# A change to a kernel

A Trainium2 kernel in raw Bass. Each change is traced through the code before it is run; then its result is given, and at the end why.

## The inputs

The reference program's inputs, by name, type and shape:

~~~text
x: float32 [16, 64, 256]
ctx_2048: float32 [16, 64, 256]
g_xattn: float32 [1]
g_ffn: float32 [1]
L0_xattn_ln_w: float32 [256]
L0_xattn_ln_b: float32 [256]
L0_xattn_wq: float32 [2048, 256]
L0_xattn_wq_scale: float32 []
L0_xattn_q_in_scale: float32 [256]
L0_xattn_wqx: float32 [2048, 256]
L0_xattn_wqx_scale: float32 []
L0_xattn_qx_in_scale: float32 [256]
L0_xattn_wk: float32 [1024, 256]
L0_xattn_wk_scale: float32 []
L0_xattn_k_in_scale: float32 [256]
L0_xattn_wv: float32 [1024, 256]
L0_xattn_wv_scale: float32 []
L0_xattn_v_in_scale: float32 [256]
L0_xattn_w_kv_x: float32 [2048, 256]
L0_xattn_qln_w: float32 [128]
L0_xattn_qln_b: float32 [128]
L0_xattn_kln_w: float32 [128]
L0_xattn_kln_b: float32 [128]
L0_xattn_qxln_w: float32 [128]
L0_xattn_qxln_b: float32 [128]
L0_xattn_kxln_w: float32 [128]
L0_xattn_kxln_b: float32 [128]
L0_xattn_wproj: float32 [256, 4096]
L0_xattn_proj_w_scale: float32 []
L0_xattn_proj_in_scale: float32 []
L0_xattn_proj_smooth: float32 [4096]
L0_ffn_router_w: float32 [16, 256]
L0_ffn_router_bias: float32 [16]
L0_ffn_Wu: float32 [16, 256, 128]
L0_ffn_Wg: float32 [16, 256, 128]
L0_ffn_Wd: float32 [16, 128, 256]
L0_ffn_Su: float32 [1, 256, 256]
L0_ffn_Sg: float32 [1, 256, 256]
L0_ffn_Sd: float32 [1, 256, 256]
~~~

## The kernel

This version passes the check below. Parts that the changes do not touch are left out, as marked.

~~~python
from contextlib import ExitStack
import numpy as np
import concourse.bass as bass
from concourse import mybir
F32 = mybir.dt.float32
F16 = mybir.dt.float16
BF16 = mybir.dt.bfloat16
U16 = mybir.dt.uint16
U32 = mybir.dt.uint32
ALU = mybir.AluOpType
ACT = mybir.ActivationFunctionType
AX = mybir.AxisListType
P = 128
NB, S, H = 16, 64, 256
TOK = NB * S
NT = TOK // P
HC = H // P
D = 128
NH, G = 16, 8
NE, TOPK, FE = 16, 2, 128
NSH = 2
NX = NE + NSH
EPS = 1e-5
FP8_MAX = 448.0
SCORE_SCALE = 1.0 / float(np.sqrt(D))
WKV_SCALE = 64.0
WF_SCALE = 16.0
NROW = 3 * NE + 1
COL = {}
# ... lines 30 to 36 left out
NCOL = _n
BANKS = [("k", 0), ("q", 0), ("q", 1), ("v", 0),
# ... lines 39 to 41 left out
XORDER = ("k", "q", "v", "qx")
FOLDS = [(kind, b, c) for group in (BANKS[0:4], BANKS[4:8], BANKS[8:12], BANKS[12:16])
         for kind, b in group for c in range(2)]
NFOLD = len(FOLDS) // 4
ON_PE = [0]
for _kind, _b, _c in FOLDS:
    ON_PE.append(ON_PE[-1] + (_kind != "vx"))
def ge(eng, sem, value):
    if isinstance(value, int) and value <= 0:
        return
    eng.wait_ge(sem, value)
def live(n, back):
    return not isinstance(n, int) or 0 <= n - back < 4 * NT
def run_steps(eng, step, between={}):
    for c in range(4):
        step(0, c)
    with eng.Fori(1, NT - 1) as t:
        for c in range(4):
            step(t, c)
    for n in range(4 * (NT - 1), 4 * NT + 4):
        between.get(n, lambda: None)()
        step(n // 4, n % 4)
def build(nc, x, cols, rowc, ident, cen, sel, ctxT, wkvN, wqN, wkN, wvN, wqxN, wpT, rwT, wffn, out):
    ctx = ExitStack()
    with ctx:
        def sb(name, shape, dt):
            return ctx.enter_context(nc.sbuf_tensor(name, shape, dt))
        def bank(name):
            return ctx.enter_context(nc.psum_tensor(name, [P, 512], F32))
        def sem(name):
            return ctx.enter_context(nc.semaphore(name))
        NU = 4
        NHT = NT // 2
        XW = 4 * HC * P
        proj_ps = [bank("proj_ps0"), bank("proj_ps1")]
        headT_ps = bank("headT_ps")
        probT_ps = bank("probT_ps")
        score_ps = bank("score_ps")
        pv_ps = [bank("pv_ps0"), bank("pv_ps1")]
        out_ps = bank("out_ps")
        wide_ps = [score_ps, out_ps, pv_ps[0], pv_ps[1]]
        xs = sb("xs", [P, NT * H], F32)
        colv = sb("colv", [P, NCOL], F32)
        rowv = sb("rowv", [P, 2 * NE], F32)
        idf = sb("idf", [P, P], F32)
        cenf = sb("cenf", [P, P], F32)
        cenb = sb("cenb", [P, P], BF16)
        idb0 = sb("idb0", [P, P], BF16)
        arena = sb("arena", [P, 32768], F16)
        xq = arena[:, 0:NT * XW]
        NW = {"k": G * D, "q": NH * D, "v": G * D, "qx": NH * D}
        whi, wlo, o = {}, {}, NT * XW
        for part in (whi, wlo):
            for kind in XORDER:
                part[kind] = arena[:, o:o + HC * NW[kind]].rearrange("p (c o) -> p c o", c=HC)
                o += HC * NW[kind]
        ctxh = sb("ctxh", [P, HC, TOK], F16)
        ctxl = sb("ctxl", [P, HC, TOK], F16)
        wkvh = sb("wkvh", [P, HC, 2 * G * D], F16)
        wkvl = sb("wkvl", [P, HC, 2 * G * D], F16)
        XHf = arena[:, 0:8192]
        XLf = arena[:, 8192:16384]
        wp = sb("wp_sb", [P, 2 * NH, H], BF16)
        rot = sb("rot", [P, 6, 512], F32)
        raw = [[rot[:, 3 * i + b, :] for b in range(3)] for i in range(2)]
        xn = rot[:, 0:4, :].rearrange("p a b -> p (a b)")
        xT = sb("xT", [P, HC, TOK], F32)
        xin = sb("xin", [P, XW], BF16)
        xpr = sb("xpr", [P, XW], F32)
        xn2 = [xpr[:, :], rot[:, 3:5, :].rearrange("p a b -> p (a b)")]
        qT = sb("qT", [P, 2, 8, P], F32)
        kT = sb("kT", [P, 2, 4, P], F32)
        vf = sb("vf", [P, 2, 512], F32)
        vh = sb("vh", [P, NU, 512], F16)
        vl16 = sb("vl16", [P, NU, 512], F16)
        wkv_stage = sb("wkv_stage", [P, 4096], F32)
        reg1 = sb("reg1", [P, 2048], F32)
        reg2 = sb("reg2", [P, 2048], F32)
        prob = [reg1[:, 512 * i:512 * i + 512] for i in range(2)]
        probn = [reg1[:, 1024 + 512 * i:1536 + 512 * i] for i in range(2)]
        ctx_st = reg2[:, :]
        probT = [reg2[:, 512 * i:512 * i + 512].bitcast(F16) for i in range(2)]
        catq = [reg2[:, 1024 + 512 * i:1536 + 512 * i].bitcast(BF16) for i in range(2)]
        wkv_st = wkv_stage[:, :]
        wpf = wp[:, :, :].rearrange("p h o -> p (h o)")
        wraw = {"q": wpf[:, 0:4096], "qx": wpf[:, 4096:8192],
                "k": kT[:, :, :, :].rearrange("p a h t -> p (a h t)").bitcast(BF16),
                "v": qT[:, 0, :, :].rearrange("p h t -> p (h t)").bitcast(BF16)}
        wraw = {k: a.rearrange("p (h i) -> p h i", i=H) for k, a in wraw.items()}
        wraw["kx"] = wkv_stage[:, 0:2048].rearrange("p (h i) -> p h i", i=H)
        vx_st = wkv_stage[:, 2048:4096].rearrange("p (c o) -> p c o", c=HC)
        yv = sb("yv", [P, 1024], BF16)
        ya = sb("ya", [P, 1024], BF16)
        ym = sb("ym", [P, 1024], F16)
        ys = sb("ys", [P, 1024], F16)
        mx = sb("mx", [P, 8], F32)
        sm = sb("sm", [P, 8], F32)
        rinv = sb("rinv", [P, 2, 8], F32)
        NLH = 12
        st = sb("st", [P, NLH, 6], F32)
        vw = sb("vw", [P, 3, NLH], F32)
        va = sb("va", [P, NLH], F32)
        vl = sb("vl", [P, NLH], F32)
        r0 = sb("r0", [P, NLH], F32)
        nw = sb("nw", [P, 2, NLH], F32)
        cw = sb("cw", [P, NLH], F32)
        sinv = sb("sinv", [P, 4 * HC], F32)
        smi = sb("smi", [P, 2 * NH], F32)
        epsc = sb("epsc", [P, 2, NLH], F32)
        lnW = sb("lnW", [P, 2, NLH], F32)
        lnI = sb("lnI", [P, 2, NLH], F32)
        newt = sb("newt", [P, 2, NLH], F32)
        th = sb("th", [P, 2], F32)
        gate = sb("gate", [P, 3], F32)
        tst = sb("tst", [P, NT, 6], F32)
        tmv = sb("tmv", [P, NT, 2], F32)
        tw = sb("tw", [P, 8, NT], F32)
        tn = sb("tn", [P, 2, NT], F32)
        NS = 4
        zh = XHf[:, 0:2048].rearrange("p (c t) -> p c t", c=HC)
        zl = XHf[:, 2048:4096].rearrange("p (c t) -> p c t", c=HC)
        zT = XLf[:, 0:4096].bitcast(F32).rearrange("p (c t) -> p c t", c=HC)
        WE = 3 * H
        wst = [XLf[:, 4096 + 2 * WE * i:4096 + 2 * WE * (i + 1)].bitcast(F32) for i in range(2)]
        weh, wel = [[a[:, :, :].rearrange("p c o -> p (c o)")[:, WE * i:WE * (i + 1)] for i in range(NS)]
                    for a in (wkvh, wkvl)]
        hs = [wkv_stage[:, 512 * i:512 + 512 * i] for i in range(2)]
        ht = [wkv_stage[:, 1024 + 512 * i:1536 + 512 * i] for i in range(2)]
        hf = [XHf[:, 4096 + 1024 * i:5120 + 1024 * i].bitcast(F32) for i in range(2)]
        hh = [XHf[:, 6144 + 512 * i:6656 + 512 * i] for i in range(NS)]
        hl = [reg1[:, 256 * i:256 * i + 256].bitcast(F16) for i in range(NS)]
        yo = [wkv_stage[:, 2048 + 256 * i:2304 + 256 * i] for i in range(NT)]
        tail = arena[:, 16384:20480].bitcast(F32)
        sel_sb = tail[0:NROW, 0:NX * P // 2].bitcast(BF16).rearrange("p (e m) -> p e m", e=NX)
        combT = tail[0:NROW, 1152:1664].bitcast(BF16)
        idb = tail[:, 1664:1728].bitcast(BF16)
        rws = tail[:, 1728:1760].rearrange("p (c e) -> p c e", c=HC)
        NTE = NT * NE
        ctxhf, ctxlf = [a[:, :, :].rearrange("p c t -> p (c t)").bitcast(F32) for a in (ctxh, ctxl)]
        rt = [ctxhf[:, NTE * i:NTE * (i + 1)].rearrange("p (t e) -> p t e", t=NT) for i in range(8)]
        m8 = ctxlf[:, 0:64].rearrange("p (t k) -> p t k", t=NT)
        i8 = ctxlf[:, 64:128].bitcast(U32).rearrange("p (t k) -> p t k", t=NT)
        i8f = ctxlf[:, 128:192].rearrange("p (t k) -> p t k", t=NT)
        rs8 = ctxlf[:, 192:216].rearrange("p (a t) -> p a t", a=3)
        cbt = ctxlf[:, 256:256 + NT * 32].bitcast(BF16).rearrange("p (t e) -> p t e", t=NT)
        def fold_bank(j):
            return (headT_ps, probT_ps, pv_ps[0], pv_ps[1])[j % 2 + (2 if j >= NFOLD else 0)]
        def fold_source(j):
            kind, b, c = FOLDS[j]
            o = slice(512 * b, 512 * b + 512)
            if kind == "vx":
                return vx_st[:, c, o], WKV_SCALE, [w[:, c, G * D + 512 * b:G * D + 512 * b + 512] for w in (wkvh, wkvl)]
            if kind == "kx":
                return fold_bank(j)[:, :], WKV_SCALE, [w[:, c, o] for w in (wkvh, wkvl)]
            return fold_bank(j)[:, :], col("in_" + kind, c), [w[kind][:, c, o] for w in (whi, wlo)]
        def col(name, c=0):
            a = COL[name][0] + c
            return colv[:, a:a + 1]
        ld_x = [sem("ld_x0"), sem("ld_x1")]
        ld_cols = sem("ld_cols")
        ld_small = sem("ld_small")
        ld_ctx = sem("ld_ctx")
        ld_wkv = sem("ld_wkv")
        cen_done = sem("cen_done")
        fold_done = sem("fold_done")
        fold_hi = sem("fold_hi")
        fold_lo = sem("fold_lo")
        ld_w = {k: sem("ld_w" + k) for k in ("k", "q", "v", "qx")}
        ld_wp = sem("ld_wp")
        ld_tail = sem("ld_tail")
        prep_done = sem("prep_done")
        tanh_done = sem("tanh_done")
        ln_in = sem("ln_in")
        ln_mid = sem("ln_mid")
        ln_root = sem("ln_root")
        dchain = sem("dchain")
        xn_done = sem("xn_done")
        xT_done = sem("xT_done")
        xT_evac = sem("xT_evac")
        xin_done = sem("xin_done")
        xclip_done = sem("xclip_done")
        xabs_done = sem("xabs_done")
        xmag_done = sem("xmag_done")
        xbig_done = sem("xbig_done")
        xgrid_done = sem("xgrid_done")
        ctx_hi = sem("ctx_hi")
        ctx_ready = sem("ctx_ready")
# ... lines 229 to 293 left out
        def _(sp):
# ... lines 295 to 304 left out
            def load(e, n, par):
                ge(sp, we_lo, n - 1)
                ge(sp, we_hi, n - 1)
                sp.dma_start(wst[par], wffn[bass.ds(e, 1), :, :].rearrange("a p n -> p (a n)")
                             if not isinstance(e, int) else wffn[e, :, :]).then_inc(we_ld[par], 16)
            load(0, 0, 0)
# ... lines 311 to 322 left out
        def _(gp):
            for k, w in (("k", wkN), ("q", wqN), ("v", wvN), ("qx", wqxN)):
                gp.dma_start(wraw[k].rearrange("p h i -> p (h i)"), w).then_inc(ld_w[k], 16)
            def load_output_weights():
                gp.wait_ge(fold_done, ON_PE[4 * NFOLD])
                gp.dma_start(wp[:, :, :], wpT.rearrange("(h p) o -> p h o", p=P)).then_inc(ld_wp, 16)
            def inputs_over_scale(T):
                gp.wait_ge(xT_evac, 4)
                ge(gp, xgrid_done, T)
                gp.tensor_tensor(xin[:, :].rearrange("p (j c t) -> p j c t", j=4, c=HC),
                                 xT[:, :, bass.ds(T * P, P)].unsqueeze(1).to_broadcast([P, 4, HC, P]),
                                 sinv[:, :].rearrange("p (j c) -> p j c", j=4).unsqueeze(3)
                                 .to_broadcast([P, 4, HC, P]), ALU.mult).then_inc(xin_done, 1)
            def context_low():
                gp.wait_ge(ctx_hi, 1)
                gp.tensor_tensor(ctxl[:, :, :].rearrange("p c t -> p (c t)"), ctx_st,
                                 ctxh[:, :, :].rearrange("p c t -> p (c t)"), ALU.subtract)\
                  .then_inc(ctx_ready, 1)
            gp.wait_ge(prep_done, 1)
            def chained(sem, ins, count):
                ins.then_inc(sem, 1)
                gp.wait_ge(sem, count)
            def variance(n, x):
                gp.wait_ge(bn_done, n + 1)
                ge(gp, coef_done, n)
                gp.tensor_tensor(vw[:, 0, :], st[:, :, 2], st[:, :, 5], ALU.add)
                chained(achain, gp.tensor_tensor(vw[:, 1, :], st[:, :, 1], st[:, :, 1], ALU.mult), 3 * n + 1)
                gp.tensor_tensor(vw[:, 0, :], vw[:, 0, :], epsc[:, x, :], ALU.add)
                chained(achain, gp.tensor_scalar(vw[:, 2, :], vw[:, 1, :], float(D), None, ALU.mult), 3 * n + 2)
                gp.tensor_tensor(va[:, :], vw[:, 2, :], vw[:, 0, :], ALU.add).then_inc(var_done, 1)
                gp.wait_ge(var_done, n + 1)
                gp.tensor_tensor(vw[:, 1, :], va[:, :], newt[:, 0, :], ALU.mult).then_inc(achain, 1)
            def coefficients(n):
                gp.wait_ge(achain, 3 * n + 3)
                gp.wait_ge(root_done, n + 1)
                chained(nchain, gp.tensor_tensor(nw[:, 0, :], vw[:, 1, :], r0[:, :], ALU.mult), 3 * n + 1)
                chained(nchain, gp.tensor_tensor(nw[:, 1, :], nw[:, 0, :], r0[:, :], ALU.mult), 3 * n + 2)
                chained(nchain, gp.tensor_tensor(nw[:, 0, :], nw[:, 1, :], newt[:, 1, :], ALU.add), 3 * n + 3)
                ge(gp, norm0_done, n)
                ge(gp, norm1_done, n)
                ge(gp, norm2_done, n)
                gp.tensor_tensor(cw[:, :], nw[:, 0, :], r0[:, :], ALU.mult).then_inc(coef_done, 1)
            def norm_bank(n, c, i):
                r = raw[c % 2][i].rearrange("p (h d) -> p h d", d=D)
                gp.wait_ge(coef_done, n + 1)
                gp.tensor_tensor(r, r, cw[:, 4 * i:4 * i + 4].unsqueeze(2).to_broadcast([P, 4, D]), ALU.mult)\
                  .then_inc((norm0_done, norm1_done, norm2_done)[i], 1)
            def values_low(t, c):
                n = NU * t + c
                gp.wait_ge(v_hi, n + 1)
                gp.tensor_tensor(vl16[:, c, :], vf[:, c % 2, :], vh[:, c, :], ALU.subtract).then_inc(v_lo, 1)
            def normalise(w, s):
                gp.wait_ge(rinv_done, w + 1)
                ge(gp, probT_done, w - 1)
                gp.tensor_tensor(probn[s].rearrange("p (g t) -> p g t", t=S),
                                 prob[s].rearrange("p (g t) -> p g t", t=S),
                                 rinv[:, s, :].unsqueeze(2).to_broadcast([P, 8, S]),
                                 ALU.mult).then_inc(probn_done, 1)
            def step(t, c):
                n = NU * t + c
                proj, attend = live(n, 0), live(n, 2)
                if attend:
                    normalise(n - 2, c % 2)
                if proj:
                    variance(n, c // 2)
                    coefficients(n)
                    norm_bank(n, c, 1)
                    norm_bank(n, c, 2)
                    values_low(t, c)
                if c == 0 and live(n, -NU):
                    inputs_over_scale(t + 1)
                if isinstance(n, int) and n == 0:
                    context_low()
                if isinstance(n, int) and n == 2:
                    load_output_weights()
            def load_tail():
                gp.wait_ge(proj_done, 4 * NU * NT)
                gp.dma_start(tail[0:NROW, 0:NX * P // 2].bitcast(BF16), sel).then_inc(ld_tail, 16)
                gp.dma_start(rws, rwT.rearrange("(c p) e -> p c e", p=P)).then_inc(ld_tail, 16)
            run_steps(gp, step, {NU * NT: load_tail})
            def low(n, j):
                gp.wait_ge(hid_hi, n + 1)
                ge(gp, down_done, n - 3)
                gp.tensor_tensor(hl[j % 4], hf[j % 2], hh[j % 4], ALU.subtract).then_inc(hid_lo, 1)
            for n in range(4):
                low(n, n)
# ... lines 409 to 412 left out
        def _(act):
# ... lines 414 to 421 left out
            def root(n, src, mid, dst):
                act.wait_ge(ln_in, n + 1)
                act.activation(mid, src, ACT.Ln).then_inc(ln_mid, 1)
                act.wait_ge(ln_mid, n + 1)
                act.activation(dst, mid, ACT.Exp, scale=-0.5).then_inc(ln_root, 1)
# ... lines 427 to 432 left out
            def fold_high(j):
                if FOLDS[j][0] == "vx":
                    act.wait_ge(ld_wkv, 16)
                else:
                    act.wait_ge(fold_done, ON_PE[j + 1])
                src, scale, (dst, _) = fold_source(j)
                act.activation(dst, src, ACT.Copy, scale=scale).then_inc(fold_hi, 1)
            for j in range(2):
                fold_high(j)
            for k in range(4):
                half, c = k // HC, k % HC
                act.wait_ge(xT_done, k + 1)
                act.activation(xT[:, c, half * 512:half * 512 + 512], wide_ps[k][:, :], ACT.Identity,
                               scale=col("lnw", c), bias=col("lnb", c)).then_inc(xT_evac, 1)
            for j in range(2, NFOLD):
                fold_high(j)
            def evacuate(n, c, i):
                act.wait_ge(proj_done, 4 * n + i + 1)
                ge(act, headT_done, 3 * (n - 2) + i + 1)
                act.activation(raw[c % 2][i], proj_ps[i % 2][:, :], ACT.Copy).then_inc(proj_evac, 1)
            def values_high(t, c):
                n = NU * t + c
                act.wait_ge(proj_done, 4 * n + 4)
                ge(act, v_lo, n - 1)
                scale = col("s_v") if c < 2 else 1.0 / WKV_SCALE
                act.activation(vf[:, c % 2, :], proj_ps[1][:, :], ACT.Copy, scale=scale).then_inc(v_full, 1)
                act.wait_ge(v_full, n + 1)
                ge(act, pv_done, n - 3)
                act.activation(vh[:, c, :], vf[:, c % 2, :], ACT.Copy).then_inc(v_hi, 1)
            def roots(n):
                act.wait_ge(var_done, n + 1)
                act.activation(vl[:, :], va[:, :], ACT.Ln).then_inc(log_done, 1)
                act.wait_ge(log_done, n + 1)
                act.activation(r0[:, :], vl[:, :], ACT.Exp, scale=-0.5).then_inc(root_done, 1)
            def norm_bank0(n, c):
                act.wait_ge(coef_done, n + 1)
                for h in range(4):
                    r = raw[c % 2][0][:, h * D:(h + 1) * D]
                    ins = act.activation(r, r, ACT.Copy, scale=cw[:, h:h + 1])
                ins.then_inc(norm0_done, 1)
            def heads_out(n, c, i):
                kind, b = BANKS[4 * c + i]
                act.wait_ge(headT_done, 3 * n + i + 1)
                ge(act, score_done, n - 1)
                if isinstance(n, int) and n == 0 and i == 0:
                    act.wait_ge(fold_done, 2 * NFOLD)
                if kind in ("q", "qx"):
                    dst = qT[:, c % 2, 4 * (b % 2):4 * (b % 2) + 4, :]
                else:
                    dst = kT[:, c % 2, :, :]
                act.activation(dst, headT_ps[:, :].rearrange("p (h t) -> p h t", h=4), ACT.Identity,
                               scale=col(kind + "w"), bias=col(kind + "b")).then_inc(headT_evac, 1)
            def expo(w, s):
                act.wait_ge(sub_done, w + 1)
                act.activation(prob[s], prob[s], ACT.Exp, scale=SCORE_SCALE).then_inc(exp_done, 1)
            def prob_high(w, s):
                act.wait_ge(probT_done, w + 1)
                ge(act, pv_done, w - 1)
                act.activation(probT[s][:, 0:512], probT_ps[:, :], ACT.Copy).then_inc(prob_hi, 1)
            def step(t, c):
                n, before = NU * t + c, (c - 1) % NU
                proj, heads, attend = live(n, 0), live(n, 1), live(n, 2)
                if proj:
                    evacuate(n, c, 0)
                if heads:
                    norm_bank0(n - 1, before)
                if proj:
                    evacuate(n, c, 1)
                if attend:
                    expo(n - 2, c % 2)
                if proj:
                    evacuate(n, c, 2)
                if heads:
                    heads_out(n - 1, before, 0)
                if proj:
                    values_high(t, c)
                if heads:
# ... lines 510 to 512 left out
                if heads:
                    heads_out(n - 1, before, 2)
                if proj:
                    roots(n)
                if isinstance(n, int) and n < 3:
                    for j in range(NFOLD * (n + 1), NFOLD * (n + 2)):
                        fold_high(j)
            def z_out(half, c):
                act.wait_ge(z_done, HC * half + c + 1)
                dst = slice(half * 512, half * 512 + 512)
                act.activation(zh[:, c, dst], z_ps[half][c][:, :], ACT.Copy)
                act.activation(zT[:, c, dst], z_ps[half][c][:, :], ACT.Copy).then_inc(z_evac, 1)
            def router_exp(half):
                act.wait_ge(rexp_in, half + 1)
                ex = rt[2][:, NHT * half:NHT * half + NHT, :]
                act.activation(ex, ex, ACT.Exp).then_inc(rexp_done, 1)
            def row_root(half):
                r = slice(NHT * half, NHT * half + NHT)
                root(2 + half, tw[:, 0, r], tw[:, 1, r], tw[:, 2, r])
            def split_hi(n, j):
                act.wait_ge(we_ld[j % 2], 16 * (n // 2 + 1) if isinstance(n, int) else 8 * (n - j % 2) + 16)
                ge(act, down_done, n - 3)
                act.activation(weh[j], wst[j % 2], ACT.Copy, scale=WF_SCALE).then_inc(we_hi, 1)
# ... lines 536 to 540 left out
            def silu(n, j):
                act.wait_ge(up_done, n + 1)
                ge(act, prod_done, n - 1)
                act.activation(hs[j % 2], ups[j % 2][0][:, :], ACT.Silu, scale=1.0 / WF_SCALE)\
                   .then_inc(silu_done, 1)
            def hidden_hi(n, j):
                act.wait_ge(hid_done, n + 1)
                ge(act, down_done, n - 3)
                act.activation(hh[j], hf[j % 2], ACT.Copy).then_inc(hid_hi, 1)
            def expert(n, j, ahead=True):
                silu(n, j)
                if ahead:
                    split_hi(n + 3, (j + 3) % 4)
                hidden_hi(n, j)
            between = {2: lambda: z_out(1, 0), 4: lambda: z_out(1, 1), 6: lambda: router_exp(1)}
            for n in range(8):
                expert(n, n % 4)
                between.get(n, lambda: None)()
            with act.Fori(2, NX // 2 - 1) as i:
                for j in range(4):
# ... lines 561 to 564 left out
        def _(pe):
            def fold(j):
                kind, b, c = FOLDS[j]
                if kind == "vx":
                    return
                ge(pe, fold_lo, j - 1)
                pe.wait_ge(ld_wkv if kind == "kx" else ld_w[kind], 16)
                m = cenf if kind == "kx" else idb0 if kind == "v" else cenb
                for h in range(4):
                    mm = pe.matmul(fold_bank(j)[:, h * D:(h + 1) * D],
                                   wraw[kind][:, 4 * b + h, c * P:c * P + P], m[:, :], start=True, stop=True)
                mm.then_inc(fold_done, 1)
# ... lines 577 to 588 left out
            def project(t, c, i):
# ... lines 590 to 595 left out
                ps = proj_ps[i % 2][:, :]
                first = isinstance(t, int) and t == 0
                if first:
                    pe.wait_ge(fold_lo, FOLDS.index((kind, b, 1)) + 1)
                k = 0
                if kind in ("kx", "vx"):
# ... lines 602 to 604 left out
                    for a, w in ((ctxh, wkvh), (ctxh, wkvl), (ctxl, wkvh)):
                        for ch in range(HC):
                            lhs = a[:, ch, bass.ds(t * P, P)]
                            mm = pe.matmul(ps, lhs, w[:, ch, o:o + 512], start=(k == 0), stop=(k == 5))
                            k += 1
                else:
                    j = XORDER.index(kind)
                    pe.wait_ge(xgrid_done, t + 1)
                    for ch in range(HC):
                        lhs = xq[:, bass.ds(t * XW + (j * HC + ch) * P, P)]
                        for w in (whi, wlo):
                            mm = pe.matmul(ps, lhs, w[kind][:, ch, 512 * b:512 * b + 512],
# ... lines 617 to 619 left out
            def head_transposes(n, c, i):
                pe.wait_ge((norm0_done, norm1_done, norm2_done)[i], n + 1)
                ge(pe, headT_evac, 3 * n + i)
                for h in range(4):
                    if i > 0:
                        dst = headT_ps[:, :].rearrange("p (g b h s) -> p g b h s", g=2, b=2, h=2)\
                            [:, h // 2, :, h % 2, :]
                    else:
                        dst = headT_ps[:, h * P:(h + 1) * P]
                    mm = pe.transpose(dst, raw[c % 2][i][:, h * D:(h + 1) * D], idf[:, :])
                mm.then_inc(headT_done, 1)
            def scores(w, s):
                pe.wait_ge(headT_evac, 3 * w + 3)
                ge(pe, sub_done, w)
                for g in range(4):
                    for b in range(2):
                        mm = pe.matmul(score_ps[:, (2 * g + b) * S:(2 * g + b + 1) * S], qT[:, s, 2 * g + b, :],
                                       kT[:, s, g, b * S:(b + 1) * S], start=True, stop=True)
                mm.then_inc(score_done, 1)
            def prob_transposes(w, s):
                pe.wait_ge(probn_done, w + 1)
                ge(pe, prob_lo, w)
                for g in range(4):
                    mm = pe.transpose(probT_ps[:, g * P:(g + 1) * P], probn[s][:, g * P:(g + 1) * P], idf[:, :])
                mm.then_inc(probT_done, 1)
            def values(w, u):
                pe.wait_ge(prob_lo, w + 1)
                pe.wait_ge(v_lo, w + 1)
                if isinstance(w, int) and w == 0:
                    pe.wait_ge(fold_lo, 4 * NFOLD)
                ge(pe, y_done, w)
                pT = probT[u % 2]
# ... lines 652 to 661 left out
            def output(w, u, tile):
                pe.wait_ge(catq_done, w + 1)
                if u == 0:
                    ge(pe, res_done, tile)
                for h in range(8):
                    mm = pe.matmul(out_ps[:, 0:H], catq[u % 2][:, h * P:(h + 1) * P], wp[:, 8 * u + h, :],
                                   start=(u == 0 and h == 0), stop=(u == NU - 1 and h == 7))
                mm.then_inc(op_done, 1)
            def z_transposes(half, c):
                pe.wait_ge(xn_done, 3 + half)
                if half == 0 and c == 0:
                    pe.wait_ge(proj_evac, 3 * NU * NT)
                    pe.wait_ge(v_full, NU * NT)
                if half == 1 and c == 0:
                    pe.wait_ge(res_done, NT)
                if half == 1:
# ... lines 678 to 682 left out
            def router(half):
                pe.wait_ge(z_evac, HC * (half + 1))
                if half == 0:
                    pe.wait_ge(ld_tail, 32)
                for j in range(NHT):
                    t = NHT * half + j
                    for c in range(HC):
                        mm = pe.matmul(logit_ps[half][:, j * NE:(j + 1) * NE], zT[:, c, t * P:(t + 1) * P],
                                       rws[:, c, :], start=(c == 0), stop=(c == HC - 1))
                mm.then_inc(logit_done, 1)
            def step(t, c):
                n, before = NU * t + c, (c - 1) % NU
                proj, heads, attend = live(n, 0), live(n, 1), live(n, 2)
                if proj:
                    project(t, c, 0)
                if attend:
                    scores(n - 2, c % 2)
                if isinstance(n, int) and n == NU * NT + 1:
                    router(0)
                if proj:
                    project(t, c, 1)
                if live(n, 3):
                    values(n - 3, (c - 3) % NU)
                if live(n, 4) and proj:
                    output(n - 4, c, t - 1)
                if proj:
                    project(t, c, 2)
                if heads:
                    head_transposes(n - 1, before, 0)
                if live(n, 4) and not proj:
                    output(n - 4, c, t - 1)
                if proj:
                    project(t, c, 3)
                if heads:
# ... lines 717 to 719 left out
                if heads:
                    head_transposes(n - 1, before, 2)
                if isinstance(n, int) and n < 3:
                    for j in range(NFOLD * (n + 1), NFOLD * (n + 2)):
                        fold(j)
                if isinstance(n, int) and n == NU - 1:
                    pe.wait_ge(ld_wp, 16)
            for j in range(2, NFOLD):
                fold(j)
            pe.wait_ge(xT_evac, 4)
            def comb_transposes(half):
                pe.wait_ge(comb_done, half + 1)
                cps = combT_ps[half][:, :].bitcast(BF16)
                for j in range(NHT):
                    mm = pe.transpose(cps[0:NROW, j * P:(j + 1) * P], cbt[:, NHT * half + j, 0:NROW], idb)
                mm.then_inc(combT_done, 1)
# ... lines 736 to 749 left out
            def first_up():
                pe.wait_ge(zl_done, 2)
                up(0, 0, 0, 0)
            run_steps(pe, step, {NU * NT: lambda: [z_transposes(0, c) for c in range(HC)],
                                 NU * NT + 3: lambda: [first_up(), comb_transposes(0)]})
            def combine(n, e, half):
                ge(pe, hid_done, n)
                pe.matmul(comb_ps[:, :], sel_sb[:, e, :] if isinstance(e, int)
                          else sel_sb[:, bass.ds(e, 1), :].rearrange("p a m -> p (a m)"),
                          combT[:, half * 512:half * 512 + 512], start=True, stop=True).then_inc(comb_rows, 1)
            def down(n, j, first, last):
                pe.wait_ge(hid_lo, n + 1)
                for i in range(4):
                    ps = pv_ps[i // 2][:, (i % 2) * H:(i % 2) * H + H]
                    ti = slice(i * P, i * P + P)
                    for k, (a, w) in enumerate(((hh, weh), (hl, weh), (hh, wel))):
                        mm = pe.matmul(ps, a[j][:, ti], w[j][:, 2 * H:3 * H],
                                       start=(first and i % 2 == 0 and k == 0), stop=(last and k == 2),
                                       skip_group_check=True)
                mm.then_inc(down_done, 1)
            def expert(n, j):
                m = n + 2
                if m < 2 * NX:
                    up(m, m % NX, m % 4, m // NX)
                if n + 1 < 2 * NX:
                    combine(n + 1, (n + 1) % NX, (n + 1) // NX)
                if n == NX:
                    pe.wait_ge(y_ready, 4)
                down(n, n % 4, n % NX == 0, n % NX == NX - 1)
# ... lines 779 to 782 left out
            for n in range(8):
                between.get(n, lambda: None)()
                expert(n, n % 4)
            with pe.Fori(2, 4) as i:
# ... lines 787 to 791 left out
            comb_transposes(1)
            for n in range(16, 20):
                if n == NX - 1:
                    pe.wait_ge(combT_evac, 2)
                expert(n, n % 4)
            with pe.Fori(5, 8) as i:
                for j in range(4):
                    up(4 * i + j + 2, 4 * i + (j + 2 - NX), (j + 2) % 4, 1)
                    combine(4 * i + j + 1, 4 * i + (j + 1 - NX), 1)
                    down(4 * i + j, j, False, False)
            for n in range(32, 36):
                expert(n, n % 4)
        @block.vector
        def _(ve):
            links = [0]
            def link(ins):
                links[0] += 1
                ins.then_inc(dchain, 1)
                ve.wait_ge(dchain, links[0])
            def newton(r, v, a, b):
                link(ve.tensor_tensor(a, v, r, ALU.mult))
                link(ve.tensor_tensor(b, a, r, ALU.mult))
                link(ve.tensor_scalar(a, b, -0.5, 1.5, ALU.mult, ALU.add))
                link(ve.tensor_tensor(r, r, a, ALU.mult))
            def row_stats(t0, t1, loads=None):
                for t in range(t0, t1):
                    if loads and t % NHT == 0:
                        ve.wait_ge(loads[t // NHT], 16)
                    ins = ve.bn_stats(tst[:, t, :], xs[:, t * H:(t + 1) * H])
                link(ins)
                for t in range(t0, t1):
                    ins = ve.bn_aggr(tmv[:, t, :], tst[:, t, :])
                link(ins)
            ve.wait_ge(ld_cols, 16)
            a0, b0 = COL["in_k"][0], COL["in_qx"][1]
            ve.reciprocal(sinv[:, :], colv[:, a0:b0])
            a0, b0 = COL["smooth"]
            ve.reciprocal(smi[:, :], colv[:, a0:b0])
            for x, h0, h1, scale in ((0, 0, 4, "s_k"), (0, 4, NLH, "s_q"), (1, 4, NLH, "s_qx")):
                ve.tensor_copy(lnW[:, x, h0:h1], col(scale).to_broadcast([P, h1 - h0]))
            link(ve.memset(lnW[:, 1, 0:4], 1.0 / WKV_SCALE))
            ve.memset(newt[:, 0, :], -0.5)
            ve.memset(newt[:, 1, :], 1.5)
            link(ve.reciprocal(lnI[:, :, :], lnW[:, :, :]))
            link(ve.tensor_tensor(lnI[:, :, :], lnI[:, :, :], lnI[:, :, :], ALU.mult))
            ve.tensor_scalar(epsc[:, :, :], lnI[:, :, :], D * EPS, None, ALU.mult)
            a0, b0 = COL["qw"][0], COL["kxw"][1]
            ve.tensor_scalar(colv[:, a0:b0], colv[:, a0:b0], float(np.sqrt(D)), None, ALU.mult).then_inc(prep_done, 1)
            ve.wait_ge(tanh_done, 1)
            ve.tensor_scalar(gate[:, 0:1], th[:, 0:1], col("s_proj"), None, ALU.mult)
            link(ve.tensor_scalar(gate[:, 1:2], th[:, 1:2], 1.0 / WF_SCALE, None, ALU.mult))
            link(ve.tensor_scalar(gate[:, 2:3], gate[:, 0:1], col("s_pin"), None, ALU.mult))
            row_stats(0, NT, ld_x)
            var, mean = tmv[:, :, 1], tmv[:, :, 0]
            ve.tensor_scalar(tw[:, 0, :], var, EPS, None, ALU.add).then_inc(ln_in, 1)
            ve.wait_ge(ln_root, 1)
            newton(tw[:, 2, :], tw[:, 0, :], tw[:, 4, :], tw[:, 5, :])
            link(ve.tensor_copy(tn[:, 0, :], tw[:, 2, :]))
            link(ve.tensor_tensor(tw[:, 4, :], tn[:, 0, :], tn[:, 0, :], ALU.mult))
            link(ve.tensor_tensor(tw[:, 5, :], tw[:, 4, :], var, ALU.mult))
            ve.tensor_scalar(tw[:, 0, :], tw[:, 5, :], EPS, None, ALU.add).then_inc(ln_in, 1)
            ve.wait_ge(ln_root, 2)
            newton(tw[:, 2, :], tw[:, 0, :], tw[:, 4, :], tw[:, 5, :])
            link(ve.tensor_tensor(tn[:, 0, :], tn[:, 0, :], tw[:, 2, :], ALU.mult))
            link(ve.scalar_tensor_tensor(tn[:, 1, :], mean, -1.0, tn[:, 0, :], ALU.mult, ALU.mult))
            for t in range(NT):
                ins = ve.tensor_scalar(xn[:, t * H:(t + 1) * H], xs[:, t * H:(t + 1) * H],
                                       tn[:, 0, t:t + 1], tn[:, 1, t:t + 1], ALU.mult, ALU.add)
                if t % NHT == NHT - 1:
                    ins.then_inc(xn_done, 1)
            def fold_low(j):
                ve.wait_ge(fold_hi, j + 1)
                src, scale, (high, low) = fold_source(j)
                ve.scalar_tensor_tensor(low, src, scale, high, ALU.mult, ALU.subtract).then_inc(fold_lo, 1)
            for j in range(2):
                fold_low(j)
            def to_grid(y, q, sems, n, wait_free=None):
                clip, absolute, mag, big, grid = sems
                ve.tensor_scalar(y, y, FP8_MAX, -FP8_MAX, ALU.min, ALU.max).then_inc(clip, 1)
                ve.wait_ge(clip, n + 1)
                ve.tensor_scalar(ya[:, :].bitcast(U16), y.bitcast(U16), 0x7FFF, None,
                                 ALU.bitwise_and).then_inc(absolute, 1)
                ve.wait_ge(absolute, n + 1)
                ve.tensor_scalar(ym[:, :], ya[:, :], 128.0, 3.0, ALU.mult, ALU.max).then_inc(mag, 1)
                ve.wait_ge(mag, n + 1)
                ve.tensor_tensor(ys[:, :], y, ym[:, :], ALU.add).then_inc(big, 1)
                ve.wait_ge(big, n + 1)
                if wait_free:
                    wait_free()
                ve.tensor_tensor(q, ys[:, :], ym[:, :], ALU.subtract).then_inc(grid, 1)
            def inputs_to_grid(T):
                ve.wait_ge(xin_done, T + 1)
                to_grid(xin[:, :], xq[:, bass.ds(T * XW, XW)], (xclip_done, xabs_done, xmag_done, xbig_done, xgrid_done), T)
            in3 = xin[:, :].rearrange("p (j c t) -> p j c t", j=4, c=HC)
            ve.wait_ge(xT_evac, HC)
            ve.tensor_tensor(in3, xT[:, :, 0:P].unsqueeze(1).to_broadcast([P, 4, HC, P]),
                             sinv[:, :].rearrange("p (j c) -> p j c", j=4).unsqueeze(3)
                             .to_broadcast([P, 4, HC, P]), ALU.mult).then_inc(xin_done, 1)
            inputs_to_grid(0)
            for j in range(2, NFOLD):
                fold_low(j)
            def stats(n, c, i):
                ve.wait_ge(proj_evac, 3 * n + i + 1)
                for h in range(4):
                    ins = ve.bn_stats(st[:, 4 * i + h, :], raw[c % 2][i][:, h * D:(h + 1) * D])
                if i == 2:
                    ins.then_inc(bn_done, 1)
            def prob_low(w, s):
                ve.wait_ge(prob_hi, w + 1)
                ve.tensor_tensor(probT[s][:, 512:1024], probT_ps[:, :], probT[s][:, 0:512],
                                 ALU.subtract).then_inc(prob_lo, 1)
            def softmax_in(w, s):
                s3 = score_ps[:, :].rearrange("p (g t) -> p g t", t=S)
                ve.wait_ge(score_done, w + 1)
                ve.tensor_reduce(mx[:, :], s3, AX.X, ALU.max).then_inc(max_done, 1)
                ve.wait_ge(max_done, w + 1)
                ge(ve, probn_done, w - 1)
                ve.tensor_tensor(prob[s].rearrange("p (g t) -> p g t", t=S), s3,
                                 mx[:, :].unsqueeze(2).to_broadcast([P, 8, S]),
                                 ALU.subtract).then_inc(sub_done, 1)
            def softmax_sum(w, s):
                ve.wait_ge(exp_done, w + 1)
                ve.tensor_reduce(sm[:, :], prob[s].rearrange("p (g t) -> p g t", t=S), AX.X,
                                 ALU.add).then_inc(sum_done, 1)
                ve.wait_ge(sum_done, w + 1)
                ve.reciprocal(rinv[:, s, :], sm[:, :]).then_inc(rinv_done, 1)
            def over_smooth(w, u):
                ve.wait_ge(pv_done, w + 1)
                y3 = yv[:, :].rearrange("p (h t) -> p h t", t=P)
                for b in range(2):
                    ins = ve.tensor_tensor(y3[:, :, b * S:(b + 1) * S],
                                           pv_ps[b][:, :].rearrange("p (h t) -> p h t", t=S),
                                           smi[:, 8 * u:8 * u + 8].unsqueeze(2).to_broadcast([P, 8, S]),
                                           ALU.mult)
                ins.then_inc(y_done, 1)
            def quantise(w, u):
                ve.wait_ge(y_done, w + 1)
                to_grid(yv[:, :], catq[u % 2], (clip_done, abs_done, mag_done, big_done, catq_done), w,
                        lambda: ge(ve, op_done, w - 1))
            def residual(t):
                ve.wait_ge(op_done, NU * (t + 1))
                xt = xs[:, bass.ds(t * H, H)]
                ve.scalar_tensor_tensor(xt, out_ps[:, 0:H], gate[:, 2:3], xt, ALU.mult, ALU.add)\
                  .then_inc(res_done, 1)
            def step(t, c):
                n, before = NU * t + c, (c - 1) % NU
                proj, heads, attend = live(n, 0), live(n, 1), live(n, 2)
                if live(n, 3):
                    prob_low(n - 3, (c - 3) % 2)
                if proj:
                    stats(n, c, 0)
                if attend:
                    softmax_in(n - 2, c % 2)
                if proj:
                    stats(n, c, 1)
                if attend:
                    softmax_sum(n - 2, c % 2)
                if proj:
                    stats(n, c, 2)
                if live(n, 3):
                    over_smooth(n - 3, (c - 3) % NU)
                if live(n, 3):
                    quantise(n - 3, (c - 3) % NU)
                if proj and c == 1 and live(n, -NU):
                    inputs_to_grid(t + 1)
                if c == 3 and live(n, NU):
                    residual(t - 1)
                if isinstance(n, int) and n == 0:
                    ve.wait_ge(ld_ctx, 16)
                    ve.tensor_copy(ctxh[:, :, :].rearrange("p c t -> p (c t)"), ctx_st).then_inc(ctx_hi, 1)
                if isinstance(n, int) and n < 3:
                    for j in range(NFOLD * (n + 1), NFOLD * (n + 2)):
                        fold_low(j)
            def rows_in(half):
                r = slice(NHT * half, NHT * half + NHT)
                ve.wait_ge(res_done, NHT * (half + 1))
                row_stats(r.start, r.stop)
                ve.tensor_scalar(tw[:, 0, r], var[:, r], EPS, None, ALU.add).then_inc(ln_in, 1)
            def rows_scale(half):
                r = slice(NHT * half, NHT * half + NHT)
                ve.wait_ge(ln_root, 3 + half)
                newton(tw[:, 2, r], tw[:, 0, r], tw[:, 4, r], tw[:, 5, r])
                link(ve.scalar_tensor_tensor(tn[:, 1, r], mean[:, r], -1.0, tw[:, 2, r], ALU.mult, ALU.mult))
            def rows_out(half):
                for j in range(NHT):
                    t = NHT * half + j
                    ins = ve.tensor_scalar(xn2[half][:, j * H:(j + 1) * H], xs[:, t * H:(t + 1) * H],
                                           tw[:, 2, t:t + 1], tn[:, 1, t:t + 1], ALU.mult, ALU.add)
                ins.then_inc(xn_done, 1)
            def z_low(half, c):
                sl = slice(half * 512, half * 512 + 512)
                ve.wait_ge(z_evac, HC * half + c + 1)
                ve.tensor_tensor(zl[:, c, sl], zT[:, c, sl], zh[:, c, sl], ALU.subtract).then_inc(zl_done, 1)
            def z_low0(half):
                z_low(half, 0)
            def z_low1(half):
                z_low(half, 1)
            iota = rowv[:, NE:2 * NE].unsqueeze(1).to_broadcast([P, NHT, NE])
            def over_experts(a):
                return a.unsqueeze(2).to_broadcast([P, NHT, NE])
            def route_top(half):
                r = slice(NHT * half, NHT * half + NHT)
                logits, biased, ex = [a[:, r, :] for a in rt[:3]]
                ve.wait_ge(logit_done, half + 1)
                link(ve.tensor_copy(logits, logit_ps[half][:, 0:NHT * NE].rearrange("p (t e) -> p t e", t=NHT)))
                ve.tensor_tensor(biased, logits, rowv[:, 0:NE].unsqueeze(1).to_broadcast([P, NHT, NE]), ALU.add)
                link(ve.tensor_reduce(rs8[:, 0, r], logits, AX.X, ALU.max))
                ve.tensor_tensor(ex, logits, over_experts(rs8[:, 0, r]), ALU.subtract).then_inc(rexp_in, 1)
                for t in range(r.start, r.stop):
                    ins = ve.max(m8[:, t, :], rt[1][:, t, :])
                link(ins)
            def route_mask(half):
                r = slice(NHT * half, NHT * half + NHT)
                m1, m2 = rt[3][:, r, :], rt[4][:, r, :]
                for t in range(r.start, r.stop):
                    ins = ve.max_index(i8[:, t, :], m8[:, t, :], rt[1][:, t, :])
                link(ins)
                link(ve.tensor_copy(i8f[:, r, :], i8[:, r, :]))
                ve.tensor_tensor(m1, iota, i8f[:, r, 0:1].to_broadcast([P, NHT, NE]), ALU.is_equal)
                link(ve.tensor_tensor(m2, iota, i8f[:, r, 1:2].to_broadcast([P, NHT, NE]), ALU.is_equal))
                link(ve.tensor_tensor(m1, m1, m2, ALU.add))
            def route_weights(half):
                r = slice(NHT * half, NHT * half + NHT)
                ex, m1, m2, comb, rem, rem2 = [a[:, r, :] for a in rt[2:8]]
                c16 = cbt[:, r, :]
                ve.wait_ge(rexp_done, half + 1)
                link(ve.tensor_tensor(m2, ex, m1, ALU.mult))
                link(ve.tensor_reduce(rs8[:, 1, r], m2, AX.X, ALU.add))
                link(ve.reciprocal(rs8[:, 2, r], rs8[:, 1, r]))
                link(ve.tensor_tensor(comb, m2, over_experts(rs8[:, 2, r]), ALU.mult))
                link(ve.tensor_copy(c16[:, :, 0:NE], comb))
                link(ve.tensor_tensor(rem, comb, c16[:, :, 0:NE], ALU.subtract))
                link(ve.tensor_copy(c16[:, :, NE:2 * NE], rem))
                link(ve.tensor_tensor(rem2, rem, c16[:, :, NE:2 * NE], ALU.subtract))
                link(ve.tensor_copy(c16[:, :, 2 * NE:3 * NE], rem2))
                ve.memset(c16[:, :, 3 * NE:4 * NE], 1.0).then_inc(comb_done, 1)
            def weights_out(half):
                ve.wait_ge(combT_done, half + 1)
                ve.tensor_copy(combT[:, half * 512:half * 512 + 512],
                               combT_ps[half][:, :].bitcast(BF16)[0:NROW, 0:512]).then_inc(combT_evac, 1)
            def in_turn(half, *parts):
                def run():
                    for part in parts:
                        part(half)
                return run
            last = NU * NT
            def split_lo(n, j):
                ve.wait_ge(we_hi, n + 1)
                ve.scalar_tensor_tensor(wel[j], wst[j % 2], WF_SCALE, weh[j], ALU.mult,
                                        ALU.subtract).then_inc(we_lo, 1)
            def first_low(n):
                return lambda half: split_lo(n, n)
            def identity16(half):
                link(ve.tensor_copy(idb, idf[:, :]))
# ... lines 1046 to 1052 left out
            def hidden(n, j):
                par = j % 2
                ve.wait_ge(silu_done, n + 1)
                ve.scalar_tensor_tensor(ht[par], ups[par][1][:, :], 1.0 / WF_SCALE, hs[par], ALU.mult,
                                        ALU.mult).then_inc(prod_done, 1)
                ve.wait_ge(prod_done, n + 1)
                ve.wait_ge(comb_rows, n + 1)
                ge(ve, hid_lo, n - 1)
                ge(ve, hid_hi, n - 1)
                ve.tensor_tensor(hf[par], ht[par], comb_ps[:, :], ALU.mult).then_inc(hid_done, 1)
            def results(half):
                ve.wait_ge(down_done, NX * (half + 1))
                for j in range(4):
                    t = 4 * half + j
                    ve.scalar_tensor_tensor(yo[t], pv_ps[j // 2][:, (j % 2) * H:(j % 2) * H + H],
                                            gate[:, 1:2], xs[:, t * H:(t + 1) * H], ALU.mult,
                                            ALU.add).then_inc(y_ready, 1)
            def expert(n, j, ahead=True):
                hidden(n, j)
                if ahead:
                    split_lo(n + 3, (j + 3) % 4)
            between = {0: in_turn(1, rows_scale), 1: in_turn(1, rows_out), 3: in_turn(1, z_low0), 4: in_turn(1, z_low1),
                       5: in_turn(1, route_top), 6: in_turn(1, route_mask), 7: in_turn(1, route_weights)}
            for n in range(8):
                expert(n, n % 4)
                between.get(n, lambda: None)()
            with ve.Fori(2, 4) as i:
                for j in range(4):
# ... lines 1081 to 1092 left out
def kernel(**inputs):
# ... lines 1094 to 1098 left out
    def per_row(a):
        return np.ascontiguousarray(a.reshape(-1, P).T)
    def by_head(w):
        return w.reshape(-1, D, H).transpose(1, 0, 2).reshape(D, -1)
    def by_chunk(w):
        return w.reshape(HC, P, -1).transpose(1, 0, 2).reshape(P, -1)
    def everywhere(a):
        return np.broadcast_to(a.reshape(1, 1), (P, 1))
    cols = np.concatenate(
# ... lines 1108 to 1110 left out
        + [everywhere(a) for a in (at["wq_scale"], at["wk_scale"], at["wqx_scale"], at["wv_scale"],
                                   at["proj_w_scale"], at["proj_in_scale"], v["g_xattn"], v["g_ffn"])], axis=1)
    rowc = np.concatenate([np.broadcast_to(ff["router_bias"][None, :], (P, NE)),
                           np.broadcast_to(np.arange(NE, dtype=np.float32)[None, :], (P, NE))], axis=1)
    sel = np.zeros((NROW, NX, P), np.float32)
    for e in range(NX):
        for r in ((e, NE + e, 2 * NE + e) if e < NE else (3 * NE,)):
            sel[r, e, :] = 1.0
    def up(we, ws):
        a = np.concatenate([we.transpose(1, 0, 2).reshape(H, NE * FE), ws[0]], axis=1)
        return a.reshape(HC, P, NX, FE).transpose(2, 1, 0, 3).reshape(NX, P, HC * FE)
# ... lines 1122 to 1133 left out
    for name, a in arrays.items():
        a = np.ascontiguousarray(a)
        feed["in_" + name] = a
        args.append(nc.dram_tensor("in_" + name, a.shape, mybir.dt.from_np(a.dtype), kind="ExternalInput").ap())
    args.append(nc.dram_tensor("out_y", (TOK, H), F32, kind="ExternalOutput").ap())
# ... lines 1139 to 1142 left out
~~~

## The check

Each version is built for the chip and then run in the instruction-level simulator with its race detector on. The run must end, and the outputs must be finite and agree with the reference within bounds. A version can fail by a data race, a semaphore race, a deadlock, NaN or inf, wrong values, a read of memory that it has not written, or a refusal by the build. The simulator fills memory that was never written with NaN and refuses most reads of bytes that still belong to an earlier tile. The race detector takes semaphore waits and drains, with what follows from them, as order. Queue order serves between TensorE's matmuls and transposes, except in the row-tile case below; on another engine it does not order a compute instruction's write after an earlier compute instruction's read, whatever the distance. It also counts as data races, when nothing orders them, two engines on one PSUM bank and 32-partition quadrant, reads included; two matmuls from different row tiles of one tiling mode into one bank and quadrant; and two Pool instructions in which different Q7 cores both read or both write the same 16 partitions, the cores being counted from each operand's start partition. A wait on an engine's compute instruction covers its earlier compute instructions. Most reads of SBUF or PSUM bytes last written under another tensor's name are refused, padding included.

## Change 1, to the kernel above

~~~diff
--- before.py
+++ after.py
@@ -131,9 +131,9 @@
         wraw["kx"] = wkv_stage[:, 0:2048].rearrange("p (h i) -> p h i", i=H)
         vx_st = wkv_stage[:, 2048:4096].rearrange("p (c o) -> p c o", c=HC)
         yv = sb("yv", [P, 1024], BF16)
-        ya = sb("ya", [P, 1024], BF16)
         ym = sb("ym", [P, 1024], F16)
         ys = sb("ys", [P, 1024], F16)
+        xm = sb("xm", [P, XW], F16)
         mx = sb("mx", [P, 8], F32)
         sm = sb("sm", [P, 8], F32)
         rinv = sb("rinv", [P, 2, 8], F32)
@@ -869,27 +869,34 @@
                 clip, absolute, mag, big, grid = sems
                 ve.tensor_scalar(y, y, FP8_MAX, -FP8_MAX, ALU.min, ALU.max).then_inc(clip, 1)
                 ve.wait_ge(clip, n + 1)
-                ve.tensor_scalar(ya[:, :].bitcast(U16), y.bitcast(U16), 0x7FFF, None,
+                ve.tensor_scalar(ym[:, :].bitcast(U16), y.bitcast(U16), 0x7FFF, None,
                                  ALU.bitwise_and).then_inc(absolute, 1)
                 ve.wait_ge(absolute, n + 1)
-                ve.tensor_scalar(ym[:, :], ya[:, :], 128.0, 3.0, ALU.mult, ALU.max).then_inc(mag, 1)
+                ve.tensor_scalar(ym[:, :], ym[:, :].bitcast(BF16), 128.0, 3.0, ALU.mult, ALU.max).then_inc(mag, 1)
                 ve.wait_ge(mag, n + 1)
                 ve.tensor_tensor(ys[:, :], y, ym[:, :], ALU.add).then_inc(big, 1)
                 ve.wait_ge(big, n + 1)
                 if wait_free:
                     wait_free()
                 ve.tensor_tensor(q, ys[:, :], ym[:, :], ALU.subtract).then_inc(grid, 1)
-            def inputs_to_grid(T):
+            xin16 = xin[:, :].bitcast(F16)
+            def inputs_magnitude(T):
                 ve.wait_ge(xin_done, T + 1)
-                to_grid(xin[:, :], xq[:, bass.ds(T * XW, XW)], (xclip_done, xabs_done, xmag_done, xbig_done, xgrid_done), T)
-            in3 = xin[:, :].rearrange("p (j c t) -> p j c t", j=4, c=HC)
-            ve.wait_ge(xT_evac, HC)
-            ve.tensor_tensor(in3, xT[:, :, 0:P].unsqueeze(1).to_broadcast([P, 4, HC, P]),
-                             sinv[:, :].rearrange("p (j c) -> p j c", j=4).unsqueeze(3)
-                             .to_broadcast([P, 4, HC, P]), ALU.mult).then_inc(xin_done, 1)
-            inputs_to_grid(0)
-            for j in range(2, NFOLD):
-                fold_low(j)
+                ve.tensor_scalar(xin[:, :], xin[:, :], FP8_MAX, -FP8_MAX, ALU.min, ALU.max).then_inc(xclip_done, 1)
+                ve.wait_ge(xclip_done, T + 1)
+                ve.tensor_scalar(xm[:, :].bitcast(U16), xin[:, :].bitcast(U16), 0x7FFF, None,
+                                 ALU.bitwise_and).then_inc(xabs_done, 1)
+                ve.wait_ge(xabs_done, T + 1)
+                ve.tensor_scalar(xm[:, :], xm[:, :].bitcast(BF16), 128.0, 3.0, ALU.mult, ALU.max).then_inc(xmag_done, 1)
+            def inputs_raise(T):
+                ve.wait_ge(xmag_done, T + 1)
+                ve.tensor_tensor(xin16, xin[:, :], xm[:, :], ALU.add).then_inc(xbig_done, 1)
+            def inputs_round(T):
+                ve.wait_ge(xbig_done, T + 1)
+                ve.tensor_tensor(xq[:, bass.ds(T * XW, XW)], xin16, xm[:, :], ALU.subtract).then_inc(xgrid_done, 1)
+            inputs_magnitude(0)
+            inputs_raise(0)
+            inputs_round(0)
             def stats(n, c, i):
                 ve.wait_ge(proj_evac, 3 * n + i + 1)
                 for h in range(4):
@@ -952,8 +959,8 @@
                     over_smooth(n - 3, (c - 3) % NU)
                 if live(n, 3):
                     quantise(n - 3, (c - 3) % NU)
-                if proj and c == 1 and live(n, -NU):
-                    inputs_to_grid(t + 1)
+                if proj and c > 0 and live(n, -NU):
+                    (inputs_magnitude, inputs_raise, inputs_round)[c - 1](t + 1)
                 if c == 3 and live(n, NU):
                     residual(t - 1)
                 if isinstance(n, int) and n == 0:
~~~

### Trace

1. Hunks in diff order.
   - Hunk 1 drops `ya` (`[P, 1024]` BF16) and adds `xm` (`[P, XW]` F16).
   - Hunk 2a changes `to_grid`: the absolute value goes into `ym` through a U16 view, and the magnitude op reads `ym[:, :].bitcast(BF16)` and writes `ym` as F16 in place.
   - Hunk 2b replaces `inputs_to_grid` by `inputs_magnitude`, `inputs_raise` and `inputs_round`, which use `xm`, `xin16` (an F16 view of `xin`), `xq`, and the semaphores `xin_done`, `xclip_done`, `xabs_done`, `xmag_done`, `xbig_done`, `xgrid_done`.
   - Hunk 2c removes from the Vector prologue `ve.wait_ge(xT_evac, HC)`, the `tensor_tensor` into `in3` with `.then_inc(xin_done, 1)`, and `for j in range(2, NFOLD): fold_low(j)`. It adds three calls for tile 0.
   - Hunk 3 spreads the three parts over c = 1, 2, 3 of each step.

2. Space. `HC` is 256 // 128 = 2, so `XW` = 4·2·128 = 1024. `ya` held 1024·2 = 2048 bytes per partition and `xm` holds 2048. The total does not move. In the printed lines, `ya` was used only inside `to_grid`, and both uses are rewritten.

3. Operands of hunk 2a. Is the in-place form legal and ordered? BF16, F16 and U16 are all 2 bytes, so element i is read and written at the same address. The writer of `ym` as U16 increments `absolute`, and `ve.wait_ge(absolute, n + 1)` stands before the read. The first op writes all 1024 columns under the name `ym`, so the bitcast read finds written bytes. The previous round's last reader of `ym` is the `ALU.subtract` that increments `grid`. For `quantise(w)`, the new write of `ym` comes after `ve.wait_ge(clip, n + 1)`, and clip(w) is a later Vector instruction than grid(w-1); a wait on an engine's compute instruction covers its earlier compute instructions. Closed.

4. Operands of hunk 2b. `xm` follows the same pattern with `xabs_done` and `xmag_done`. `xin16` is written from `xin` in place, element for element, and `inputs_round` waits on `xbig_done`. The later Pool write of `xin` is held by `ge(gp, xgrid_done, T)`, and `xgrid_done` is incremented by the last reader of `xin16`. Buffers and order hold, provided the parts run at all.

5. Who supplies `xin` for tile 0? The new prologue calls `inputs_magnitude(0)`, which begins with `ve.wait_ge(xin_done, T + 1)`, that is `xin_done >= 1`. Before the change, the Vector `tensor_tensor` into `in3` made that first increment. It is removed. The remaining printed increment is in Pool's `inputs_over_scale(T)`, `.then_inc(xin_done, 1)`. Its only printed call is `if c == 0 and live(n, -NU): inputs_over_scale(t + 1)`, so the first call is `inputs_over_scale(1)`. The printed Pool program has no call with 0: after `gp.wait_ge(prep_done, 1)` come definitions and then `run_steps`.

6. Could Pool's call for T = 1 satisfy the wait by accident? Run Pool step (0, 0), n = 0. `proj` is true, `attend` false. `variance(0, 0)` comes first and waits `gp.wait_ge(bn_done, n + 1)`, i.e. 1. `bn_done` is incremented by Vector's `stats(n, c, i)` at i = 2, inside Vector's step (0, 0), which follows the prologue. Vector is parked on `xin_done >= 1` before that. Even the T = 1 call has its own `ge(gp, xgrid_done, T)`, i.e. `xgrid_done >= 1`, which Vector reaches only after `inputs_round(0)`. So Vector waits on Pool and Pool waits on Vector.

7. Might an omitted line increment `xin_done`? The passing version needs exactly value 1 from Vector and value 2 from Pool for T = 1. The omitted lines are unchanged, and an extra increment there would let `inputs_to_grid(1)` start before Pool wrote tile 1. The printed lines therefore place the first increment with the removed op.

8. The other removed block. `FOLDS` has 32 entries from 16 banks, so `NFOLD` = 8. The prologue loop ran `fold_low(2)` to `fold_low(7)`, raising `fold_lo` from 2 to 8. Now only `fold_low(0)` and `fold_low(1)` run there, and the step code starts at `NFOLD * (n + 1)` = 8. Do others depend on the count? TensorE's prologue runs `for j in range(2, NFOLD): fold(j)`, with `ge(pe, fold_lo, j - 1)`:
   - fold(2) needs 1: met.
   - fold(3) needs 2: met.
   - fold(4) needs 3: nothing gives it before Vector's step 0, where the next `fold_low`, number 8, stands.

   TensorE therefore never reaches `pe.wait_ge(xT_evac, 4)` or `project(0, 0, 0)`. This is a second cycle, independent of step 6: even with `xin_done` supplied, Vector in step 0 would wait for `proj_evac >= 1`, which needs `proj_done` from TensorE.

9. ScalarE under the same state. `fold_high(0)`, `fold_high(1)`, the four `xT_evac` copies, `fold_high(2)` and `fold_high(3)` can finish. `fold_high(4)` waits `fold_done >= ON_PE[5]` = 5, since groups start with k, q, q, v and no "vx" falls in the first eight entries as printed. `fold_done` stays at 4. ScalarE stops too. Low halves for folds 2 to 7 in `wlo` are never written, but no read of them is reached.

10. Hunk 3 in a middle trip, t = 3: c = 1 runs magnitude(4), c = 2 raise(4), c = 3 round(4). Pool's `inputs_over_scale(4)` at c = 0 waits `xgrid_done >= 4`, made by round(3) at t = 2, c = 3. For the last tile `live(n, -NU)` is false at t = 7. That spread is consistent, and it plays no part in the stop.

11. Does anything fail before the stop? The instructions that run ahead of it (`row_stats`, xn, folds 0 to 3, the xT evacuations) are untouched and carry their own waits. No new operand breaks a printed rule. Semaphore increments keep one producer per value.

12. Forecast. Two faults stand, both certain on every schedule: Vector's wait for `xin_done >= 1` with no producer that can run, and TensorE's wait for `fold_lo >= 3` with no producer that can run. Vector, Pool, TensorE and ScalarE all end parked, before any wrong value can be read. The version should be reported as a deadlock.

Verdict before the run: it deadlocks (chance of passing: 2 in 100).

### Result

The version deadlocked.

~~~text
DeadlockException: Deadlock detected!
simulate(): machine quiescent with 35 timeline(s) still parked — deadlock:
  core 0 I-142: parked on SemWait { wait: SyncWait { sync_type: semaphore, id: 135, ant_name: Some("bn_done"), wait_mode: sem_ge_imm, wait_value: Some(1), wait_reg: None }, receive_overhead_ns: 35 }
  core 0 I-1513: parked on SemWait { wait: SyncWait { sync_type: semaphore, id: 109, ant_name: Some("fold_lo"), wait_mode: sem_ge_imm, wait_value: Some(3), wait_reg: None }, receive_overhead_ns: 12 }
  core 0 I-3922: parked on SemWait { wait: SyncWait { sync_type: semaphore, id: 125, ant_name: Some("xin_done"), wait_mode: sem_ge_imm, wait_value: Some(1), wait_reg: None }, receive_overhead_ns: 7 }
[cut]
~~~

## Trying a fix

Steps 5, 6 and 8 found both faults. I-3922 waits for `xin_done` 1, whose producer was deleted; I-1513 is `fold(4)` waiting for `fold_lo` 3; I-142 is `variance(0, 0)` waiting for `bn_done` 1. The message is cut. Both deleted prologue pieces must return.

~~~diff
--- before.py
+++ after.py
@@ -895,7 +895,14 @@
                 ve.wait_ge(xbig_done, T + 1)
                 ve.tensor_tensor(xq[:, bass.ds(T * XW, XW)], xin16, xm[:, :], ALU.subtract).then_inc(xgrid_done, 1)
+            in3 = xin[:, :].rearrange("p (j c t) -> p j c t", j=4, c=HC)
+            ve.wait_ge(xT_evac, HC)
+            ve.tensor_tensor(in3, xT[:, :, 0:P].unsqueeze(1).to_broadcast([P, 4, HC, P]),
+                             sinv[:, :].rearrange("p (j c) -> p j c", j=4).unsqueeze(3)
+                             .to_broadcast([P, 4, HC, P]), ALU.mult).then_inc(xin_done, 1)
             inputs_magnitude(0)
             inputs_raise(0)
             inputs_round(0)
+            for j in range(2, NFOLD):
+                fold_low(j)
             def stats(n, c, i):
                 ve.wait_ge(proj_evac, 3 * n + i + 1)
~~~

The Vector product again supplies tile 0 and `xin_done` 1, and the loop raises `fold_lo` from 2 to 8 before step 0. The three-part rounding and the in-place views stay. The remaining risk is a fault the deadlock hid: the reuse of `xm`, `ym` or `xin16`, or the spread over c = 1, 2, 3. Each printed reuse has a wait behind the earlier reader, and the space total is unchanged, so a pass is likely. Chance of passing: 93 in 100.

The patched version passed the check.

The run confirms that the two restored pieces together end the deadlock; neither was tested alone, and the patched version was not run on a chip. The patch cures the fault: tile 0 of `xin` and the low halves of folds 2 to 7 are written again. It adds no order beyond the kernel before the change, and keeps `xm`, the in-place views and the three-step spread.

## Why change 1 failed

A wait whose value nothing supplies never ends; the rule comes from the code and the message. Before the change, Vector's own `in3` multiply and its prologue `fold_low` loop supplied these values. The two cycles are separate by the code, not by the message, since Vector's first stop stands ahead of where the loop was. A chip would be harmed too (not run): the Trainium skill, in Debugging Trainium Hangs, lists an unsatisfiable set of semaphore waits as a cause of hangs.

The trace in hindsight. The forecast was right. Step 5 decided it, step 6 closed the first cycle, and step 8 found the second. Step 7 reasoned about left-out lines, and the parked wait on value 1 settles that nothing there supplied it in that run. The last sentence of step 11 is too wide: the change removed the increments that gave `xin_done` 1 and `fold_lo` 3, as steps 5 and 8 say. Step 9 rests partly on left-out TensorE lines for the first folds and `xT_done`; its ScalarE stop at `fold_high(4)` is not among the lines shown of the cut message. The patched version keeps the in-place `ym`, `xm` and `xin16` forms and the three-step spread and passed, so steps 3, 4 and 10 hold in the simulator.

To carry over. When a change rewrites a prologue around a helper, list each semaphore increment in the deleted lines and find who now supplies that value to every remaining wait, including loops on other engines such as `fold` that count on it.
